# A change to a kernel

A Trainium2 kernel in raw Bass for eight cores. Each change is traced through the code before it is run; then its result is given, and at the end why.

## The inputs

The reference program's inputs, by name, type and shape, before any split over the cores:

~~~text
x: float32 [4, 128, 1024]
ctx_2048: float32 [4, 2048, 1024]
mask_BxSxS2_ff0: float32 [4, 128, 2048]
L0_xattn_Wq: float32 [1024, 1024]
L0_xattn_bq: float32 [1024]
L0_xattn_Wk: float32 [1024, 1024]
L0_xattn_bk: float32 [1024]
L0_xattn_Wv: float32 [1024, 1024]
L0_xattn_bv: float32 [1024]
L0_attn_Wq: float32 [1024, 1024]
L0_attn_Wk: float32 [1024, 1024]
L0_attn_Wv: float32 [1024, 1024]
L0_attn_Wo: float32 [1024, 1024]
L0_attn_rms_w: float32 [1024]
L0_ffn_w_gate: float32 [4096, 1024]
L0_ffn_w_up: float32 [4096, 1024]
L0_ffn_w_down: float32 [1024, 4096]
L0_ffn_ln_weight: float32 [4096]
~~~

## The kernel

This version passes the check below. Parts that the changes do not touch are left out, as marked.

~~~python
import math
from contextlib import ExitStack
import numpy as np
import concourse.bass as bass
from concourse import mybir
ALU = mybir.AluOpType
ACT = mybir.ActivationFunctionType
F32 = mybir.dt.float32
BF16 = mybir.dt.bfloat16
FP8 = mybir.dt.float8e4
I16 = mybir.dt.int16
AX = mybir.AxisListType
CORES = 8
NB = 4
P = 128
OWN = NB * P // CORES
E = 1024
EB = E // P
# ... lines 19 to 21 left out
BT = 512 // P
VT = KO // P
I = 4096
IH = I // 2
IC = IH // 512
NH = 16
HD = E // NH
# ... lines 29 to 33 left out
ULK = 3 * EB + VT
ULQ, ULV, UWO = ULK + 8, ULK + 16, ULK + 24
UNITS = ULK + 32
LOADS = [*UC[0:2], *UQ, *UC[2:4], *UK[0:4], *UC[4:8], *UK[4:8], *UC[8:12], *UV[0:4], *UC[12:], *UV[4:8], *range(ULK, UNITS)]
R, RL = 8, 4
# ... lines 39 to 48 left out
SLOT, TURN, LAST = ring_slots()
# ... lines 50 to 59 left out
ROUNDED = {"exp": 2, "keys": (4, 5, 6, 8), "merged": 12, "maximum": 15, "context": NG, "values": UP + 10,
           "decay": UP + 9, "scores": UP + 15, "norm": UP + 15, "output": DOWN,
           "hidden": DOWN + 3}
TERNARY = {"keys": (3, 4, 5, 7), "merged": 9, "maximum": 12, "context": NG, "values": UP + 8,
           "decay": UP + 8, "scores": UP + 10, "output": DOWN, "exp": 2, "hidden": DOWN + 2}
# ... lines 65 to 72 left out
def dma_order():
    before = list(zip(GATE_BEFORE + UP_BEFORE + DOWN_BEFORE, FFN_ORDER))
    order = []
    for n in range(UNITS + 1):
        order += [("f", f) for b, f in before if b == n]
        order += [("a", k) for k in LOADS[n:n + 1]]
    return order
ORDER = dma_order()
MASK_AFTER = (UC[3], UC[3], UC[7], UC[11])
def rounds_on_act(r):
# ... lines 83 to 89 stand in the diff
        def at(name, kib, shape, dt):
            return nc.alloc_sbuf_tensor_at(name, shape, dt, offset=base + int(kib * KIB))
        def f_room(f):
# ... lines 93 to 98 left out
        raw = [at(f"ffn_raw{f}", f_room(f), [P, 2048], F32) for f in range(NF)]
        w16 = [at(f"w16_{f}", f_room(f), [P, 2, 2048], I16)[:, :, 0:1024] for f in range(NF)]
        tern = [at(f"tern{f}", f_room(f - f % NG + f % NG // 4) + (2, 6, 0, 4)[f % 4], [P, 2, 1024], FP8) for f in range(DOWN)]
        tern += [at(f"tern{f}", f_room(f), [P, 2, 2048], BF16)[:, :, 0:1024] for f in range(DOWN, NF)]
        ring = [at(f"ring{s}", 128 + 4 * s, [P, 1024], F32) for s in range(R)]
        keysT = at("keysT", 188, [P, EB, 512], F32)
        x = at("x", 160, [P, E], F32)
        xT = at("xT", 164, [P, EB, P], F32)
        vnew = at("vnew", 32, [P, E], F32)
        stage = at("stage", 172, [P, E], F32)
        ktok = at("ktok", 172, [P, E], F32)
        qT = at("qT", 176, [P, EB, P], F32)
        pT = at("pT", 180, [P, BT, P], F32)
        junk = at("junk", 186, [P, 2048], FP8)
# ... lines 113 to 130 stand in the diff
        xqT = at("xqT", 184, [P, EB, OWN], BF16)
        hq16 = at("hq16", 24, [P, IH], I16)
        hqb = at("hqb", 28, [P, IH], BF16)
        hqT = at("hqT", 160, [P, IH // P, P], BF16)
        at_small = [204 * KIB]
        def small(name, shape, dt=F32):
            n = int(np.prod(shape[1:])) * (2 if dt in (BF16, I16) else 4)
            t = at(name, at_small[0] / KIB, shape, dt)
            at_small[0] += (n + 31) // 32 * 32
            return t
        ident = small("ident", [P, P])
# ... lines 142 to 155 stand in the diff
        rsum = small("rsum", [P, KB])
# ... lines 157 to 178 stand in the diff
            return ps[0:rows, b:b + 2, :].rearrange("p b c -> p (b c)")
        def sem(name):
            return es.enter_context(nc.semaphore(name))
        x_landed = sem("x_landed")
        ident_landed = sem("ident_landed")
# ... lines 184 to 186 left out
        rot_landed = sem("rot_landed")
        decay_landed = sem("decay_landed")
        wrms_landed = sem("wrms_landed")
        lnw_landed = sem("lnw_landed")
        ring_landed = [sem(f"ring_landed{s}") for s in range(R)]
        ffn_landed = [sem(f"ffn_landed{s}") for s in range(NG)]
        out_landed = sem("out_landed")
# ... lines 194 to 199 stand in the diff
        unit_used = sem("unit_used")
        tx_done = sem("tx_done")
        tq_done = sem("tq_done")
# ... lines 203 to 206 left out
        own_done = sem("own_done")
# ... lines 208 to 211 left out
        to_done = sem("to_done")
# ... lines 213 to 227 left out
        exp_done = sem("exp_done")
        alpha_done = sem("alpha_done")
        pT_ready = sem("pT_ready")
# ... lines 231 to 237 stand in the diff
        lqT_done = sem("lqT_done")
        v_act, v_dve = sem("v_act"), sem("v_dve")
        a_evac = sem("a_evac")
# ... lines 241 to 248 stand in the diff
        abs_act, abs_dve = sem("abs_act"), sem("abs_dve")
        tot_ready = sem("tot_ready")
        scales = sem("scales")
# ... lines 252 to 263 left out
        y_done = sem("y_done")
        def wait_unit(eng, k):
            eng.wait_ge(ring_landed[SLOT[k]], 16 * TURN[k])
# ... lines 267 to 272 left out
        def _(sp):
            sp.dma_start(x[:], x_in).then_inc(x_landed, 16)
            sp.dma_start(ident[:], ident_in).then_inc(ident_landed, 16)
            def source(k):
                for first, units in enumerate((UQ, UK, UV)):
                    if k in units:
                        return wx[EB * first + units.index(k)]
                return ctx[UC.index(k)] if k < ULK else wl[k - ULK]
            for kind, n in ORDER:
                if kind == "a":
                    if LAST[n] is not None:
                        sp.wait_ge(unit_used, LAST[n] + 1)
                    sp.dma_start(ring[SLOT[n]][:], source(n)).then_inc(ring_landed[SLOT[n]], 16)
                else:
                    m, u = divmod(n, NG)
                    if m == 1 and u < 2:
                        sp.wait_ge(scores_done, KB)
                    elif m == 1 and u < FIRST_UP + 1:
                        sp.wait_ge(pv_done, 1)
                    elif m == 1:
                        sp.wait_ge(ternary, u + 1)
                    elif m == 2 and u < OVER_UP:
                        sp.wait_ge(ternary, UP + FIRST_UP + u + 1)
                    elif m == 2 and u < OVER_UP + 2:
                        sp.wait_ge(unit_used, UNITS)
                    elif m == 2:
                        sp.wait_ge(gate_done, u - OVER_UP - 1)
                    sp.dma_start(raw[n][:], wf[n]).then_inc(ffn_landed[n % NG], 16)
                if (kind, n) == ("a", UQ[-1]):
                    sp.dma_start(bias[:], bqk).then_inc(bias_landed, 16)
                for b, mark in enumerate(MASK_AFTER):
                    if (kind, n) == ("a", mark):
                        if b >= 2:
                            sp.wait_ge(pt_done, b - 1)
                        sp.dma_start(sc[:, b % 2, :], mask[:, 512 * b:512 * b + 512]).then_inc(mask_landed[b % 2], 16)
                if (kind, n) == ("a", UV[-1]):
# ... lines 309 to 322 stand in the diff
            nc.gpsimd.memset(ones[:], 1.0).then_inc(consts_made, 1)
# ... lines 324 to 333 stand in the diff
                    pool.wait_ge(rstd_ready, n)
                nc.gpsimd.tensor_scalar(vpe[:], v, scale, eps, ALU.mult, ALU.add).then_inc(pchain, 1)
                pool.wait_ge(pchain, n + 2)
                nc.gpsimd.tensor_tensor(rstd[:, n:n + 1], vpe[:], mhalf[:], ALU.pow).then_inc(rstd_ready, 1)
        @block.scalar
        def _(act):
            done = {"abs": 0, "round": 0, "sums": 0}
# ... lines 341 to 345 left out
            def sum_abs(upto):
                for f in FFN_ORDER[done["abs"]:upto]:
                    if sums_on_act(f):
                        wait_ffn(act, f)
                        done["sums"] += 1
                        junk_free(abs_act, done["sums"])
                        nc.scalar.activation(junk[:], raw[f][:], ACT.Abs, accum_out=absacc[:, f:f + 1],
                                             saturate=False).then_inc(abs_act, 1)
                done["abs"] = max(done["abs"], upto)
            def round_weights(upto):
                for r in range(done["round"], upto):
# ... lines 357 to 360 left out
                    nc.scalar.activation(w16[r], raw[r][:].rearrange("p (h c) -> p h c", h=2), ACT.Copy, scale=wscale[:, m:m + 1]).then_inc(round_act, 1)
                done["round"] = max(done["round"], upto)
            def take_tokens(n):
                act.wait_ge(tx_done, 2 * n + 1)
                nc.scalar.copy(xT[:, 0:4, :].rearrange("p c t -> p (c t)"), ps[:, 4, :]).then_inc(xT_act, 1)
            def take_keys(t, b=4):
                cols = slice(t % BT * P, t % BT * P + P)
                act.wait_ge(keys_transposed, 2 * t + 1)
                if t < VT:
                    ins = nc.scalar.copy(keysT[:, 0:4, cols], ps[:, b, :].rearrange("p (c t) -> p c t", c=4))
                else:
                    for c in range(4):
                        ins = nc.scalar.activation(keysT[:, c, cols], ps[:, 4, c * P:(c + 1) * P], ACT.Identity,
                                                   bias=bias[:, EB + c:EB + c + 1])
# ... lines 375 to 378 left out
            act.wait_ge(unit_used, UQ[-1] + 1)
            nc.scalar.copy(stage[:, 0:512], ps[:, 2, :]).then_inc(q_act, 1)
# ... lines 381 to 387 left out
            for b in range(KB):
# ... lines 389 to 392 left out
                nc.scalar.activation(sc[:, b % 2, :], sc[:, b % 2, :], ACT.Exp, bias=negmax[:, b:b + 1],
                                     accum_out=rsum[:, b:b + 1]).then_inc(exp_done, 1)
                if b:
                    nc.scalar.activation(alpha[:, b:b + 1], kmax[:, b - 1:b], ACT.Exp, bias=negmax[:, b:b + 1]).then_inc(alpha_done, 1)
                if b == 1:
                    act.wait_ge(unit_used, UK[-1] + 1)
                    nc.scalar.copy(ktok[:, 0:512], ps[:, 0, :]).then_inc(k_act, 1)
# ... lines 400 to 406 left out
                        take_keys(BT * (b + 1) + j)
                        if b == MEAN_BLOCK:
                            round_weights(ROUNDED["keys"][j])
# ... lines 410 to 416 stand in the diff
            act.wait_ge(ltk_done, 1)
# ... lines 418 to 440 stand in the diff
            for ic in range(IC):
# ... lines 442 to 452 stand in the diff
                if ic >= 2:
                    act.wait_ge(hw_done, ic - 1)
                    act.wait_ge(hsq_done, ic - 1)
                act.wait_ge(gate_done, ic + 1)
                nc.scalar.activation(hid[:, ic % 2, :], ps[:, ic, :], ACT.Silu, scale=scg[:]).then_inc(silu_done, 1)
# ... lines 458 to 460 left out
                nc.scalar.activation(junk[:, 0:512], hid[:, ic % 2, :], ACT.Square,
                                     accum_out=hss[:, ic:ic + 1], saturate=False).then_inc(hsq_done, 1)
            round_weights(ROUNDED["hidden"])
            for m in (0, 2):
                cols = slice(512 * m, 512 * m + 512)
                act.wait_ge(hscale_done, 1)
                nc.scalar.activation(hq16[:, cols], hw[:, cols], ACT.Copy, scale=hsc[:]).then_inc(hq16_act, 1)
            act.wait_ge(thq_done, 1)
            nc.scalar.copy(hqT[:, 0:8, :].rearrange("p c t -> p (c t)"), ps[:, 3, :].bitcast(BF16)).then_inc(hqT_act, 1)
# ... lines 470 to 472 left out
        def _(dve):
            count = [0]
            done = {"abs": 0, "round": 0}
            def link(ins):
                count[0] += 1
                ins.then_inc(chain, 1)
                dve.wait_ge(chain, count[0])
            def sum_abs(upto):
                for f in FFN_ORDER[done["abs"]:upto]:
                    if not sums_on_act(f):
                        wait_ffn(dve, f)
                        nc.vector.tensor_reduce(absacc[:, f:f + 1], raw[f][:], AX.X, ALU.add,
                                                apply_absolute_value=True).then_inc(abs_dve, 1)
                done["abs"] = max(done["abs"], upto)
            def mean_sum(m):
# ... lines 488 to 491 left out
                nc.vector.tensor_reduce(tot[:, m:m + 1], absacc[:, NG * m:NG * m + NG], AX.X, ALU.add).then_inc(tot_ready, 1)
            def mean_take(m):
                dve.wait_ge(mean_done, m + 1)
                link(nc.vector.tensor_scalar(wmean[:, m:m + 1], ps[:, MEAN_BANK[m], 0:1], 1.0 / (I * E), 1e-5,
                                             ALU.mult, ALU.max))
# ... lines 497 to 503 left out
            def make_ternary(upto):
                for r in range(done["round"], upto):
                    m, n = divmod(r, NG)
                    scale = wscale[:, m:m + 1]
# ... lines 508 to 518 left out
            def layer_stats(src):
                for h in range(2):
                    ins = nc.vector.bn_stats(stats[:, h, :], src[:, 512 * h:512 * h + 512])
                link(ins)
                nc.vector.bn_aggr(mv[:], stats[:].rearrange("p h s -> p (h s)")).then_inc(var_ready, 1)
# ... lines 524 to 526 left out
            def take_tokens(n):
                dve.wait_ge(tx_done, 2 * n + 2)
                nc.vector.tensor_copy(xT[:, 4:8, :].rearrange("p c t -> p (c t)"), ps[:, 5, :]).then_inc(xT_dve, 1)
            dve.wait_ge(x_landed, 16)
            layer_stats(x)
            dve.wait_ge(ident_landed, 16)
            nc.vector.tensor_copy(identb[:], ident[:]).then_inc(consts_made, 1)
            normalise(stage[:], x[:], 0).then_inc(normed, 1)
            take_tokens(0)
            def take_keys(t, b=4):
                cols = slice(t % BT * P, t % BT * P + P)
# ... lines 538 to 547 left out
            dve.wait_ge(unit_used, UQ[-1] + 1)
            nc.vector.tensor_copy(stage[:, 512:E], ps[:, 3, :]).then_inc(q_dve, 1)
# ... lines 550 to 556 left out
            for b in range(KB):
# ... lines 558 to 564 left out
                link(nc.vector.tensor_reduce(kmax[:, b:b + 1], block_sc, AX.X, ALU.max))
                if b:
                    link(nc.vector.tensor_tensor(kmax[:, b:b + 1], kmax[:, b:b + 1], kmax[:, b - 1:b], ALU.max))
                nc.vector.tensor_scalar(negmax[:, b:b + 1], kmax[:, b:b + 1], -1.0, None, ALU.mult).then_inc(max_done, 1)
                if b == 1:
                    dve.wait_ge(unit_used, UK[-1] + 1)
                    nc.vector.tensor_copy(ktok[:, 512:E], ps[:, 1, :]).then_inc(k_dve, 1)
# ... lines 572 to 574 left out
                if b == KB - 1:
                    make_ternary(TERNARY["maximum"])
                    dve.wait_ge(bv_landed, 16)
                    dve.wait_ge(unit_used, UV[-1] + 1)
                    for h in range(2):
                        half = slice(512 * h, 512 * h + 512)
                        nc.vector.tensor_tensor(vnew[:, half], ps[:, h, :], vnew[:, half], ALU.add).then_inc(vnew_done, 1)
                dve.wait_ge(pt_done, b + 1)
                nc.vector.tensor_copy(pT[:].rearrange("p c t -> p (c t)"), ps[:, 7, :]).then_inc(pT_ready, 1)
                if b < KB - 1:
# ... lines 585 to 588 left out
                    dve.wait_ge(unit_used, UC[BT * b + BT - 1] + 1)
                    if b:
                        dve.wait_ge(alpha_done, b)
                        dve.wait_ge(merged, b)
                        nc.vector.scalar_tensor_tensor(octx[:], octx[:], alpha[:, b:b + 1], pair(2), ALU.mult, ALU.add).then_inc(merged, 1)
                    else:
                        nc.vector.tensor_copy(octx[:], pair(2)).then_inc(merged, 1)
# ... lines 596 to 599 left out
            for b in range(1, KB):
                before = rsum[:, 0:1] if b == 1 else den[:, b - 1:b]
                link(nc.vector.scalar_tensor_tensor(den[:, b:b + 1], before, alpha[:, b:b + 1], rsum[:, b:b + 1], ALU.mult, ALU.add))
            link(nc.vector.reciprocal(rinv[:, 0:1], den[:, KB - 1:KB]))
            link(nc.vector.tensor_tensor(rinv[:, 1:2], rinv[:, 0:1], alpha[:, KB - 1:KB], ALU.mult))
            dve.wait_ge(merged, KB - 1)
            link(nc.vector.scalar_tensor_tensor(x[:], octx[:], rinv[:, 1:2], x[:], ALU.mult, ALU.add))
            make_ternary(TERNARY["context"])
            dve.wait_ge(pv_done, 1)
            for h in range(2):
                cols = slice(512 * h, 512 * h + 512)
                nc.vector.scalar_tensor_tensor(x[:, cols], ps[:, 2 + h, :], rinv[:, 0:1], x[:, cols],
                                               ALU.mult, ALU.add).then_inc(x_added, 1)
            dve.wait_ge(x_added, 2)
# ... lines 614 to 643 stand in the diff
            dve.wait_ge(unit_used, UWO)
            nc.vector.tensor_copy(vtok[:, 512:E], ps[:, 1, :]).then_inc(v_dve, 1)
            make_ternary(TERNARY["decay"])
            dve.wait_ge(decay_landed, 16)
            for par in range(2):
                dve.wait_ge(a_done, par + 1)
# ... lines 650 to 679 stand in the diff
            dve.wait_ge(lnb_done, IC)
            sum_abs(SUMMED["products"])
            def hidden(ic):
                cols = slice(512 * ic, 512 * ic + 512)
                dve.wait_ge(up_done, ic + 1)
                dve.wait_ge(silu_done, ic + 1)
                nc.vector.scalar_tensor_tensor(hid[:, ic % 2, :], ps[:, 4 + ic, :], scu[:], hid[:, ic % 2, :],
                                               ALU.mult, ALU.mult).then_inc(hid_done, 1)
# ... lines 688 to 690 left out
                nc.vector.tensor_tensor(hw[:, cols], hid[:, ic % 2, :], lnb[:, cols], ALU.mult).then_inc(hw_done, 1)
                dve.wait_ge(hw_done, ic + 1)
                return nc.vector.tensor_reduce(hmax[:, ic:ic + 1], hw[:, cols], AX.X, ALU.max, apply_absolute_value=True)
# ... lines 694 to 698 left out
            link(ins)
            nc.vector.tensor_reduce(hst[:, 1:2], hmax[:], AX.X, ALU.max)
            dve.wait_ge(hsq_done, IC)
            nc.vector.tensor_reduce(hst[:, 0:1], hss[:], AX.X, ALU.add).then_inc(hst_ready, 1)
            dve.wait_ge(swap_done, 1)
            dve.wait_ge(hst_ready, 1)
            nc.vector.tensor_tensor(hsum[:], hst[:, 0:1], ps[:, 1, 0:1], ALU.add).then_inc(var_ready, 1)
            link(nc.vector.tensor_tensor(amax[:, 1:2], hst[:, 1:2], ps[:, 1, 1:2], ALU.max))
            round_ahead(ROUNDED_ON_DVE[2][0])
            dve.wait_ge(rstd_ready, 5)
            link(nc.vector.tensor_scalar(amax[:, 1:2], amax[:, 1:2], rstd[:, 4:5], 1e-5, ALU.mult, ALU.max))
            link(nc.vector.reciprocal(s127[:, 1:2], amax[:, 1:2]))
            nc.vector.scalar_tensor_tensor(hsc[:], s127[:, 1:2], 127.0, rstd[:, 4:5], ALU.mult, ALU.mult).then_inc(hscale_done, 1)
            dve.wait_ge(hscale_done, 1)
            for m in (1, 3):
                cols = slice(512 * m, 512 * m + 512)
                nc.vector.tensor_scalar(hq16[:, cols], hw[:, cols], hsc[:], 127.0, ALU.mult, ALU.min).then_inc(hq16_dve, 1)
            for m in range(4):
                cols = slice(512 * m, 512 * m + 512)
# ... lines 718 to 721 left out
                nc.vector.tensor_scalar(hqb[:, cols], hq16[:, cols], -128.0, 127.0, ALU.max, ALU.min).then_inc(hq_done, 1)
            make_ternary(TERNARY["hidden"])
            dve.wait_ge(thq_done, 2)
# ... lines 725 to 733 stand in the diff
                pe.wait_ge(normed, n + 1)
                for c in range(EB):
                    ins = nc.tensor.transpose(ps[:, 4 + c // 4, (c % 4) * P:(c % 4 + 1) * P],
                                              stage[:, c * P:(c + 1) * P], ident[:])
# ... lines 738 to 741 left out
            def project(units, b, chunks, lhs):
                for c in chunks:
                    wait_unit(pe, units[c])
                    for h in range(2):
# ... lines 746 to 751 stand in the diff
                    if c % 4 == 3:
                        ins.then_inc(done, 1)
            def transpose_keys(t, b=4):
# ... lines 755 to 762 left out
                transpose_features(ring[SLOT[UC[t]]] if t < VT else ktok, b, keys_transposed)
            def scores(b):
                pe.wait_ge(keysT_act, BT * (b + 1))
                pe.wait_ge(keysT_dve, BT * (b + 1))
                for c in range(EB):
                    ins = nc.tensor.matmul(ps[:, 6, :], qT[:, c, :], keysT[:, c, :], start=(c == 0), stop=(c == EB - 1))
                ins.then_inc(scores_done, 1)
            def block_values(b):
                pe.wait_ge(exp_done, b + 1)
                for c in range(BT):
                    ins = nc.tensor.transpose(ps[:, 7, c * P:(c + 1) * P], sc[:, b % 2, c * P:(c + 1) * P], ident[:])
                ins.then_inc(pt_done, 1)
                for c in range(BT):
# ... lines 776 to 784 left out
                    values = ring[SLOT[UC[t]]] if t < VT else vnew
# ... lines 786 to 788 left out
                    if t < VT:
                        ins.then_inc(unit_used, 1)
# ... lines 791 to 795 left out
            pe.wait_ge(ident_landed, 16)
# ... lines 797 to 799 left out
            project(UQ, 2, range(EB), xT)
# ... lines 801 to 809 left out
            for b, (units, chunks) in enumerate(((UK, range(0, 4)), (UK, range(4, 8)), (UV, range(0, 4)), (UV, range(4, 8)))):
# ... lines 811 to 813 left out
                if units is UV and chunks[0] == 0:
                    pe.wait_ge(k_act, 1)
                    pe.wait_ge(k_dve, 1)
                project(units, 0, chunks, xT)
                if b == MEAN_BLOCK:
                    pe.wait_ge(scales, 1)
# ... lines 820 to 841 stand in the diff
            pe.wait_ge(lqT_done, 1)
            pe.wait_ge(scales, 2)
            for par in range(2):
                rows = slice(HD * par, HD * par + HD)
                for hp in range(NH // 2):
                    ins = nc.tensor.matmul(ps[:, (5, 2)[par], hp * OWN:(hp + 1) * OWN], lkT[rows, hp, :], lqT[rows, hp, :],
                                           start=True, stop=True)
                ins.then_inc(a_done, 1)
# ... lines 850 to 880 stand in the diff
                for c in range(EB):
                    f = first + 4 * ic + c // 2
                    pe.wait_ge(ternary, f + 1)
                    for t in range(2):
                        ins = nc.tensor.matmul(ps[OWN * t:OWN * t + OWN, b + ic, :], xqT[:, c, :],
                                               tern[f][:, c % 2, 512 * t:512 * t + 512], start=(c == 0), stop=(c == EB - 1))
                ins.then_inc(done, 1)
            pe.wait_ge(lnb_done, IC)
            for ic in range(IC):
# ... lines 890 to 896 stand in the diff
                pe.wait_ge(hq_done, 2 * m + 2)
                for c in range(8):
                    j = 8 * m + c
                    ins = nc.tensor.transpose(ps[:, 3 + m, :].bitcast(BF16)[:, c * P:(c + 1) * P], hqb[:, j * P:(j + 1) * P], identb[:])
# ... lines 901 to 903 left out
            for ib in range(I // P):
# ... lines 905 to 907 left out
                for h in range(2):
                    ins = nc.tensor.matmul(ps[OWN * h:OWN * h + OWN, 2, :], hqT[:, j, OWN * t:OWN * t + OWN], tern[f][:, ib % 2, 512 * h:512 * h + 512],
                                           start=(ib == 0), stop=(ib == I // P - 1))
            ins.then_inc(down_done, 1)
def _constants(half):
    own = np.arange(OWN * half, OWN * half + OWN)
    order = np.concatenate([own, np.arange(OWN * (1 - half), OWN * (1 - half) + OWN)])
    freq = (1.0 / 1024.0) ** np.linspace(0.0, 1.0, HD // 4, dtype=np.float32)
    freq = np.concatenate([freq.astype(np.float32), np.zeros(HD // 4, np.float32)])
    theta = order.astype(np.float32)[:, None] * freq[None, :]
# ... lines 918 to 923 stand in the diff
    diff = own[None, :] - order[:, None]
# ... lines 925 to 931 stand in the diff
        for ic in range(IC):
            rows[t, ic, ic, t] = 1.0
    return rows.reshape(2 * IC, IC * P)
def kernel(**inputs):
    import concourse.bacc as _bacc
    from concourse.bass_utils import run_bass_kernel_spmd as _run
    a = {k: np.asarray(v) for k, v in inputs.items()}
    ctx = a["ctx_2048"]
    def rows(w_io):
        return w_io.reshape(EB, P, E)
    def hidden_units(w):
        return w.reshape(2, IC, 512, EB // 2, 2, P).transpose(1, 3, 5, 4, 0, 2).reshape(NG, P, 2048)
    down = a["L0_ffn_w_down"].T.reshape(NG, 2, P, E).transpose(0, 2, 1, 3).reshape(NG, P, 2048)
    shared = {
        "wx": np.concatenate([rows(a[f"L0_xattn_W{n}"].T) for n in "qkv"]),
        "bqk": np.concatenate([a[f"L0_xattn_b{n}"].reshape(EB, P) for n in "qk"]).T,
        "bv": a["L0_xattn_bv"],
        "wl": np.concatenate([rows(a[f"L0_attn_W{n}"]) for n in "kqvo"]),
        "wf": np.concatenate([hidden_units(a["L0_ffn_w_gate"]), hidden_units(a["L0_ffn_w_up"]), down]),
        "lnw_in": np.stack([a["L0_ffn_ln_weight"].reshape(2 * IC, 512), _spread()], axis=1),
        "rmsw": a["L0_attn_rms_w"].reshape(EB, P).T,
        "ident_in": np.eye(P, dtype=np.float32),
# ... lines 954 to 973 stand in the diff
        maps.append({k: one[k] if k in one else shared[k] for k in names})
    nc = _bacc.Bacc("TRN2", target_bir_lowering=False, num_devices=CORES)
    args = [nc.dram_tensor(k, maps[0][k].shape, F32, kind="ExternalInput").ap() for k in names]
    out = nc.dram_tensor("out", (OWN, E), F32, kind="ExternalOutput").ap()
    build(nc, *args, out)
    r = _run(nc, maps, core_ids=list(range(CORES)))
    return np.stack([np.concatenate([r.results[2 * b]["out"], r.results[2 * b + 1]["out"]]) for b in range(NB)])
~~~

## The check

Each version is built for the chip and then run in the instruction-level simulator with its race detector on. The run must end, and the outputs must be finite and agree with the reference within bounds. A version can fail by a data race, a semaphore race, a deadlock, NaN or inf, wrong values, a read of memory that it has not written, or a refusal by the build. The simulator fills memory that was never written with NaN and refuses most reads of bytes that still belong to an earlier tile. The race detector takes semaphore waits and drains, with what follows from them, as order. Queue order serves between TensorE's matmuls and transposes, except in the row-tile case below; on another engine it does not order a compute instruction's write after an earlier compute instruction's read, whatever the distance. It also counts as data races, when nothing orders them, two engines on one PSUM bank and 32-partition quadrant, reads included; two matmuls from different row tiles of one tiling mode into one bank and quadrant; and two Pool instructions in which different Q7 cores both read or both write the same 16 partitions, the cores being counted from each operand's start partition. A wait on an engine's compute instruction covers its earlier compute instructions. Most reads of SBUF or PSUM bytes last written under another tensor's name are refused, padding included.

## Change 1, to the kernel above

~~~diff
--- before.py
+++ after.py
@@ -83,7 +83,7 @@
     return r % NG not in ROUNDED_ON_DVE[r // NG]
 def sums_on_act(f):
     return f % NG not in SUMMED_ON_DVE[f // NG]
-def build(nc, x_in, mask, ctx, wx, bqk, bv, wl, wf, lnw_in, rmsw, rot_cos, rot_sin, decay, ident_in, swap_in, out):
+def build(nc, x_in, mask, ctx, wx, bqk, bv, wl, wf, lnw_in, rmsw, rot_in, decay, ident_in, swap_in, out):
     es = ExitStack()
     with es:
         base = (nc.sbuf_base + 31) // 32 * 32
@@ -113,18 +113,18 @@
         octx = at("octx", 168, [P, E], F32)
         sc = at("sc", 182, [P, 2, 512], F32)
         rot1 = at("rot1", 180, [P, E], F32)
-        otok = at("otok", 164, [P, E], F32)
+        otok = at("otok", 164, [P, E // 2], F32)
         asb = at("asb", 160, [P, 2, 512], F32)
-        xd = at("xd", 168, [P, E], F32)
+        xd = at("xd", 168, [P, E // 2], F32)
         rot2 = at("rot2", 172, [P, E], F32)
-        oT = at("oT", 172, [P, EB, P], F32)
+        oT = at("oT", 172, [P, EB, OWN], F32)
         lkT = at("lkT", 176, [P, EB, P], F32)
         vtok = at("vtok", 180, [P, E], F32)
         lqT = at("lqT", 184, [P, EB, OWN], F32)
-        xn3 = at("xn3", 160, [P, E], F32)
+        xn3 = at("xn3", 160, [P, E // 2], F32)
         hw = at("hw", 160, [P, IH], F32)
-        xq16 = at("xq16", 172, [P, E], I16)
-        xqb = at("xqb", 174, [P, E], BF16)
+        xq16 = at("xq16", 172, [P, E // 2], I16)
+        xqb = at("xqb", 174, [P, E // 2], BF16)
         hid = at("hid", 172, [P, 2, 512], F32)
         lnw = at("lnw", 164, [2 * IC, 2, 512], F32)
         lnb = at("lnb", 176, [P, IH], F32)
@@ -142,14 +142,11 @@
         swap = small("swap", [P, P])
         identb = small("identb", [P, P], BF16)
         ones = small("ones", [P, P])
-        cosT = small("cosT", [P, HD])
-        sinT = small("sinT", [P, HD])
+        rot = small("rot", [P, 4, HD])
         bias = small("bias", [P, 2 * EB])
         wrms = small("wrms", [P, EB])
-        mhalf = small("mhalf", [P, 1])
         stats = small("stats", [P, 2, 6])
         mv = small("mv", [P, 2])
-        vpe = small("vpe", [P, 1])
         rstd = small("rstd", [P, 5])
         kmax = small("kmax", [P, KB])
         negmax = small("negmax", [P, KB])
@@ -157,22 +154,17 @@
         alpha = small("alpha", [P, KB])
         den = small("den", [P, KB])
         rinv = small("rinv", [P, 2])
-        ssq = small("ssq", [P, 1])
         absacc = small("absacc", [P, NF])
         tot = small("tot", [P, 3])
         wmean = small("wmean", [P, 3])
         wscale = small("wscale", [P, 3])
         amax = small("amax", [P, 2])
         s127 = small("s127", [P, 2])
-        isx = small("isx", [P, 1])
-        scg = small("scg", [P, 1])
-        scu = small("scu", [P, 1])
         hss = small("hss", [P, IC])
         hmax = small("hmax", [P, IC])
         hst = small("hst", [P, 2])
-        hsum = small("hsum", [P, 1])
-        hsc = small("hsc", [P, 1])
-        yscale = small("yscale", [P, 1])
+        scalars = small("scalars", [P, 10])
+        mhalf, vpe, ssq, ssum, isx, scg, scu, hsum, hsc, yscale = (scalars[:, n:n + 1] for n in range(10))
         assert base + at_small[0] <= nc.sbuf_usable_end, (base + at_small[0], nc.sbuf_usable_end)
         ps = es.enter_context(nc.psum_tensor("ps", [P, 8, 512], F32))
         def pair(b, rows=P):
@@ -194,6 +186,10 @@
         consts_made = sem("consts_made")
         var_ready = sem("var_ready")
         ssq_ready = sem("ssq_ready")
+        ssum_ready = sem("ssum_ready")
+        xstats_ready = sem("xstats_ready")
+        xmax_ready = sem("xmax_ready")
+        xswap_done = sem("xswap_done")
         rstd_ready = sem("rstd_ready")
         chain = sem("chain")
         pchain = sem("pchain")
@@ -231,7 +227,7 @@
         merged = sem("merged")
         vnew_done = sem("vnew_done")
         x_added = sem("x_added")
-        xd_act, xd_dve = sem("xd_act"), sem("xd_dve")
+        xd_act = sem("xd_act")
         krot_done = sem("krot_done")
         qrot_done = sem("qrot_done")
         lkT_act, lkT_dve = sem("lkT_act"), sem("lkT_dve")
@@ -241,8 +237,6 @@
         o_act, o_dve = sem("o_act"), sem("o_dve")
         oT_act, oT_dve = sem("oT_act"), sem("oT_dve")
         xscale_done = sem("xscale_done")
-        xd_kept = sem("xd_kept")
-        xq16_done = sem("xq16_done")
         xq_done = sem("xq_done")
         xqT_done = sem("xqT_done")
         lnb_done = sem("lnb_done")
@@ -309,14 +303,13 @@
                     sp.wait_ge(ternary, FIRST_UP + 1)
                     sp.dma_start(vnew[:], bv.partition_broadcast(P)).then_inc(bv_landed, 16)
                 if (kind, n) == ("a", UC[8]):
-                    sp.dma_start(cosT[:], rot_cos).then_inc(rot_landed, 16)
-                    sp.dma_start(sinT[:], rot_sin).then_inc(rot_landed, 16)
+                    sp.dma_start(rot[:].rearrange("p k d -> p (k d)"), rot_in).then_inc(rot_landed, 16)
                     sp.dma_start(swap[:], swap_in).then_inc(ident_landed, 16)
                     sp.dma_start(wrms[:], rmsw).then_inc(wrms_landed, 16)
             sp.wait_ge(y_done, 1)
             for h in range(2):
                 sp.dma_start(out[:, 512 * h:512 * h + 512],
-                             xd[OWN * h:OWN * h + OWN, 0:512]).then_inc(out_landed, 16)
+                             xd[OWN * h:OWN * h + OWN, :]).then_inc(out_landed, 16)
             sp.wait_ge(out_landed, 32)
         @block.gpsimd
         def _(pool):
@@ -324,10 +317,10 @@
             nc.gpsimd.memset(mhalf[:], -0.5).then_inc(pchain, 1)
             pool.wait_ge(pchain, 1)
             for n, (v, scale, eps) in enumerate([(mv[:, 1:2], 1.0, 1e-5), (mv[:, 1:2], 1.0, 1e-5),
-                                                 (ssq[:], 1.0 / E, 1e-5), (mv[:, 1:2], 1.0, 1e-5),
+                                                 (ssum[:], 1.0 / E, 1e-5), (mv[:, 1:2], 1.0, 1e-5),
                                                  (hsum[:], 1.0 / I, 1e-6)]):
                 if n == 2:
-                    pool.wait_ge(ssq_ready, 1)
+                    pool.wait_ge(ssum_ready, 1)
                 else:
                     pool.wait_ge(var_ready, n + 1 if n < 2 else n)
                 if n:
@@ -410,7 +403,7 @@
             round_weights(ROUNDED["context"])
             take_tokens(1)
             act.wait_ge(own_done, 1)
-            nc.scalar.copy(xd[:, 0:512], ps[:, 6, :]).then_inc(xd_act, 1)
+            nc.scalar.copy(xd[:], ps[:, 6, :]).then_inc(xd_act, 1)
             round_weights(NG)
             act.dma_start(asb[:], decay).then_inc(decay_landed, 16)
             sum_abs(DOWN)
@@ -418,23 +411,27 @@
             nc.scalar.copy(lkT[:, 0:4, :].rearrange("p c t -> p (c t)"), ps[:, 6, :]).then_inc(lkT_act, 1)
             round_weights(ROUNDED["values"])
             act.wait_ge(ltq_done, 1)
-            nc.scalar.copy(lqT[:].rearrange("p c t -> p (c t)"), ps[:, 4, :]).then_inc(lqT_done, 1)
+            nc.scalar.copy(lqT[:].rearrange("p (h j) t -> p j h t", h=2), ps[:, 4, :].rearrange("p (j h t) -> p j h t", j=4, h=2)).then_inc(lqT_done, 1)
             act.wait_ge(unit_used, UWO)
             nc.scalar.copy(vtok[:, 0:512], ps[:, 0, :]).then_inc(v_act, 1)
             round_weights(ROUNDED["scores"])
             act.wait_ge(o_done, 1)
-            nc.scalar.copy(otok[:, 0:512], ps[:, 6, :]).then_inc(o_act, 1)
+            nc.scalar.copy(otok[:, 0:256], ps[:, 6, 0:256]).then_inc(o_act, 1)
             junk_free(ssq_ready, 1)
+            act.wait_ge(o_act, 1)
             act.wait_ge(o_dve, 1)
-            nc.scalar.activation(junk[:, 0:E], pair(6), ACT.Square, accum_out=ssq[:],
+            nc.scalar.activation(junk[:, 0:512], otok[:], ACT.Square, accum_out=ssq[:],
                                  saturate=False).then_inc(ssq_ready, 1)
             round_weights(ROUNDED["norm"])
             act.wait_ge(to_done, 1)
             act.wait_ge(wrms_landed, 16)
-            for c in range(4):
-                ins = nc.scalar.activation(oT[:, c, :], ps[:, 4, c * P:(c + 1) * P], ACT.Copy, scale=wrms[:, c:c + 1])
+            for j in range(2):
+                for h in range(2):
+                    c = 4 * h + j
+                    ins = nc.scalar.activation(oT[:, c, :], ps[:, 4, j * P + h * OWN:j * P + h * OWN + OWN], ACT.Copy, scale=wrms[:, c:c + 1])
             ins.then_inc(oT_act, 1)
             act.wait_ge(to_done, 2)
+            act.wait_ge(ssq_ready, 1)
             act.dma_start(lnw[:], lnw_in).then_inc(lnw_landed, 16)
             round_weights(ROUNDED["output"])
             sum_abs(SUMMED["output"])
@@ -442,11 +439,9 @@
                 act.wait_ge(spread_done, ic + 1)
                 nc.scalar.copy(lnb[:, 512 * ic:512 * ic + 512], ps[:, 4 + ic, :]).then_inc(lnb_done, 1)
             sum_abs(SUMMED["residual"])
-            act.wait_ge(xscale_done, 1)
-            nc.scalar.activation(xq16[:, 0:512], xn3[:, 0:512], ACT.Copy, scale=s127[:, 0:1]).then_inc(xq16_done, 1)
             act.wait_ge(txq_done, 1)
-            nc.scalar.copy(xqT[:].rearrange("p c t -> p (c t)"), ps[:, 2, 0:256].bitcast(BF16)).then_inc(xqT_done, 1)
-            nc.scalar.copy(xd[OWN:P, 0:512], xd[OWN:P, 512:E]).then_inc(xd_kept, 1)
+            nc.scalar.copy(xqT[:].rearrange("p (h j) t -> p j h t", h=2),
+                           ps[:, 2, 0:256].bitcast(BF16).rearrange("p (j h t) -> p j h t", j=4, h=2)).then_inc(xqT_done, 1)
             sum_abs(SUMMED["tokens"])
             act.wait_ge(scg_ready, 1)
             for ic in range(IC):
@@ -614,30 +609,27 @@
             layer_stats(x)
             normalise(stage[:], x[:], 1).then_inc(normed, 1)
             take_tokens(1)
-            dve.wait_ge(own_done, 1)
-            nc.vector.tensor_copy(xd[:, 512:E], ps[:, 7, :]).then_inc(xd_dve, 1)
-            def rotate(dst, b, rows):
-                heads = "p (h d) -> p h d"
+            def rotate(dst, src, k, heads):
+                cols = slice(0, heads * HD)
+                whole = "p (h d) -> p h d"
                 halves = "p (h s d) -> p h s d"
-                table = [rows, NH, HD]
-                src = pair(b, rows)
-                nc.vector.tensor_tensor(rot1[0:rows].rearrange(heads, h=NH), src.rearrange(heads, h=NH),
-                                        cosT[0:rows].unsqueeze(1).broadcast_to(table), ALU.mult)
+                nc.vector.tensor_tensor(rot1[:, cols].rearrange(whole, h=heads), src.rearrange(whole, h=heads),
+                                        rot[:, k, :].unsqueeze(1).broadcast_to([P, heads, HD]), ALU.mult)
                 for s in range(2):
                     d = slice(32 * s, 32 * s + 32)
-                    ins = nc.vector.tensor_tensor(dst[0:rows].rearrange(halves, h=NH, s=2)[:, :, s, :],
-                                                  src.rearrange(halves, h=NH, s=2)[:, :, 1 - s, :],
-                                                  sinT[0:rows, d].unsqueeze(1).broadcast_to([rows, NH, 32]), ALU.mult)
+                    ins = nc.vector.tensor_tensor(dst[:, cols].rearrange(halves, h=heads, s=2)[:, :, s, :],
+                                                  src.rearrange(halves, h=heads, s=2)[:, :, 1 - s, :],
+                                                  rot[:, k + 1, d].unsqueeze(1).broadcast_to([P, heads, 32]), ALU.mult)
                 link(ins)
-                return nc.vector.tensor_tensor(dst[0:rows], dst[0:rows], rot1[0:rows], ALU.add)
+                return nc.vector.tensor_tensor(dst[:, cols], dst[:, cols], rot1[:, cols], ALU.add)
             make_ternary(NG)
-            dve.wait_ge(rot_landed, 32)
+            dve.wait_ge(rot_landed, 16)
             dve.wait_ge(unit_used, ULQ)
-            rotate(rot2, 0, P).then_inc(krot_done, 1)
+            rotate(rot2, pair(0), 0, NH).then_inc(krot_done, 1)
             dve.wait_ge(ltk_done, 2)
             nc.vector.tensor_copy(lkT[:, 4:8, :].rearrange("p c t -> p (c t)"), ps[:, 7, :]).then_inc(lkT_dve, 1)
             dve.wait_ge(unit_used, ULV)
-            rotate(rot2, 2, OWN).then_inc(qrot_done, 1)
+            rotate(rot2, ps[:, 2, :], 2, NH // 2).then_inc(qrot_done, 1)
             mean_sum(1)
             mean_take(1)
             make_ternary(TERNARY["values"])
@@ -650,30 +642,41 @@
                 nc.vector.tensor_tensor(asb[:, par, :], ps[:, (5, 2)[par], :], asb[:, par, :], ALU.mult).then_inc(a_evac, 1)
             make_ternary(TERNARY["scores"])
             dve.wait_ge(o_done, 1)
-            nc.vector.tensor_copy(otok[:, 512:E], ps[:, 7, :]).then_inc(o_dve, 1)
+            nc.vector.tensor_copy(otok[:, 256:512], ps[:, 7, 0:256]).then_inc(o_dve, 1)
             dve.wait_ge(to_done, 2)
             dve.wait_ge(wrms_landed, 16)
-            for c in range(4, EB):
-                ins = nc.vector.tensor_scalar(oT[:, c, :], ps[:, 3, (c - 4) * P:(c - 3) * P], wrms[:, c:c + 1], None, ALU.mult)
+            for j in range(2, 4):
+                for h in range(2):
+                    c = 4 * h + j
+                    ins = nc.vector.tensor_scalar(oT[:, c, :], ps[:, 3, (j - 2) * P + h * OWN:(j - 2) * P + h * OWN + OWN],
+                                                  wrms[:, c:c + 1], None, ALU.mult)
             ins.then_inc(oT_dve, 1)
+            dve.wait_ge(ssq_ready, 1)
+            dve.wait_ge(xswap_done, 1)
+            nc.vector.tensor_tensor(ssum[:], ssq[:], ps[:, 7, 0:1], ALU.add).then_inc(ssum_ready, 1)
             make_ternary(TERNARY["output"])
             sum_abs(SUMMED["output"])
             dve.wait_ge(unit_used, UNITS)
             dve.wait_ge(rstd_ready, 3)
-            link(nc.vector.scalar_tensor_tensor(xd[:], pair(0), rstd[:, 2:3], xd[:], ALU.mult, ALU.add))
-            layer_stats(xd)
+            dve.wait_ge(xd_act, 1)
+            link(nc.vector.scalar_tensor_tensor(xd[:], ps[:, 0, :], rstd[:, 2:3], xd[:], ALU.mult, ALU.add))
+            nc.vector.bn_stats(stats[:, 0, :], xd[:]).then_inc(xstats_ready, 1)
+            dve.wait_ge(xswap_done, 2)
+            link(nc.vector.tensor_copy(stats[:, 1, :], ps[:, 3, 0:6]))
+            nc.vector.bn_aggr(mv[:], stats[:].rearrange("p h s -> p (h s)")).then_inc(var_ready, 1)
             dve.wait_ge(var_ready, 3)
             link(nc.vector.tensor_scalar(xn3[:], xd[:], mv[:, 0:1], None, ALU.subtract))
-            link(nc.vector.tensor_reduce(amax[:, 0:1], xn3[:], AX.X, ALU.max, apply_absolute_value=True))
+            nc.vector.tensor_reduce(amax[:, 0:1], xn3[:], AX.X, ALU.max, apply_absolute_value=True).then_inc(xmax_ready, 1)
+            dve.wait_ge(xmax_ready, 1)
+            dve.wait_ge(xswap_done, 3)
+            link(nc.vector.tensor_tensor(amax[:, 0:1], amax[:, 0:1], ps[:, 3, 0:1], ALU.max))
             dve.wait_ge(rstd_ready, 4)
             link(nc.vector.tensor_scalar(amax[:, 0:1], amax[:, 0:1], rstd[:, 3:4], 1e-5, ALU.mult, ALU.max))
             link(nc.vector.reciprocal(s127[:, 0:1], amax[:, 0:1]))
             nc.vector.scalar_tensor_tensor(s127[:, 0:1], s127[:, 0:1], 127.0, rstd[:, 3:4], ALU.mult, ALU.mult).then_inc(xscale_done, 1)
             dve.wait_ge(xscale_done, 1)
-            link(nc.vector.tensor_scalar(xq16[:, 512:E], xn3[:, 512:E], s127[:, 0:1], 127.0, ALU.mult, ALU.min))
-            nc.vector.tensor_scalar(xqb[:, 512:E], xq16[:, 512:E], -128.0, 127.0, ALU.max, ALU.min).then_inc(xq_done, 1)
-            dve.wait_ge(xq16_done, 1)
-            nc.vector.tensor_scalar(xqb[:, 0:512], xq16[:, 0:512], -128.0, 127.0, ALU.max, ALU.min).then_inc(xq_done, 1)
+            link(nc.vector.tensor_scalar(xq16[:], xn3[:], s127[:, 0:1], 127.0, ALU.mult, ALU.min))
+            nc.vector.tensor_scalar(xqb[:], xq16[:], -128.0, 127.0, ALU.max, ALU.min).then_inc(xq_done, 1)
             link(nc.vector.tensor_scalar(isx[:], amax[:, 0:1], 1.0 / 127.0, None, ALU.mult))
             nc.vector.tensor_scalar(scg[:], isx[:], wmean[:, 0:1], None, ALU.mult).then_inc(scg_ready, 1)
             link(nc.vector.tensor_scalar(scu[:], isx[:], wmean[:, 1:2], None, ALU.mult))
@@ -725,9 +728,8 @@
             nc.vector.tensor_copy(hqT[:, 8:16, :].rearrange("p c t -> p (c t)"), ps[:, 4, :].bitcast(BF16)).then_inc(hqT_dve, 1)
             link(nc.vector.tensor_scalar(yscale[:], amax[:, 1:2], 1.0 / 127.0, wmean[:, 2:3], ALU.mult, ALU.mult))
             make_ternary(NF)
-            dve.wait_ge(xd_kept, 1)
             dve.wait_ge(down_done, 1)
-            nc.vector.scalar_tensor_tensor(xd[:, 0:512], ps[:, 2, :], yscale[:], xd[:, 0:512], ALU.mult, ALU.add).then_inc(y_done, 1)
+            nc.vector.scalar_tensor_tensor(xd[:], ps[:, 2, :], yscale[:], xd[:], ALU.mult, ALU.add).then_inc(y_done, 1)
         @block.tensor
         def _(pe):
             def transpose_tokens(n):
@@ -746,6 +748,16 @@
                         ins = nc.tensor.matmul(ps[:, b + h, :], lhs[:, c, :], ring[SLOT[units[c]]][:, 512 * h:512 * h + 512],
                                                start=(c == 0), stop=(c == EB - 1))
                     ins.then_inc(unit_used, 1)
+            def project_halves(units, b, chunks, lhs):
+                for c in chunks:
+                    wait_unit(pe, units[c])
+                    for h in range(2):
+                        ins = nc.tensor.matmul(ps[OWN * h:OWN * h + OWN, b, :], lhs[:, c, 0:OWN],
+                                               ring[SLOT[units[c]]][:, 512 * h:512 * h + 512],
+                                               start=(c == 0), stop=(c == EB - 1))
+                    ins.then_inc(unit_used, 1)
+            def across(src, b, n, done):
+                nc.tensor.matmul(ps[:, b, 0:n], swap[:], src, start=True, stop=True).then_inc(done, 1)
             def transpose_features(src, b, done):
                 for c in range(EB):
                     ins = nc.tensor.transpose(ps[:, b + c // 4, (c % 4) * P:(c % 4 + 1) * P], src[:, c * P:(c + 1) * P], ident[:])
@@ -820,22 +832,20 @@
                 block_values(b)
             transpose_tokens(1)
             for h in range(2):
-                for t in range(2):
-                    ins = nc.tensor.matmul(ps[OWN * t:OWN * t + OWN, 6 + h, :], ident[:, 0:OWN], x[:, 512 * h:512 * h + 512],
-                                           start=True, stop=True)
+                ins = nc.tensor.matmul(ps[OWN * h:OWN * h + OWN, 6, :], ident[:, 0:OWN], x[:, 512 * h:512 * h + 512],
+                                       start=True, stop=True)
             ins.then_inc(own_done, 1)
             project(range(ULK, ULK + EB), 0, range(EB), xT)
-            project(range(ULQ, ULQ + EB), 2, range(EB), xT)
+            project_halves(range(ULQ, ULQ + EB), 2, range(EB), xT)
             pe.wait_ge(krot_done, 1)
             pe.wait_ge(xd_act, 1)
-            pe.wait_ge(xd_dve, 1)
             transpose_features(rot2, 6, ltk_done)
             project(range(ULV, ULV + EB), 0, range(MEAN_CHUNK), xT)
             mean_weight(1)
             project(range(ULV, ULV + EB), 0, range(MEAN_CHUNK, EB), xT)
             pe.wait_ge(qrot_done, 1)
-            for c in range(EB):
-                ins = nc.tensor.transpose(ps[:, 4, c * OWN:(c + 1) * OWN], rot2[0:OWN, c * P:(c + 1) * P], ident[0:OWN, 0:OWN])
+            for j in range(4):
+                ins = nc.tensor.transpose(ps[:, 4, j * P:(j + 1) * P], rot2[:, j * P:(j + 1) * P], ident[:])
             ins.then_inc(ltq_done, 1)
             pe.wait_ge(lkT_act, 1)
             pe.wait_ge(lkT_dve, 1)
@@ -850,31 +860,37 @@
             pe.wait_ge(a_evac, 2)
             pe.wait_ge(v_act, 1)
             pe.wait_ge(v_dve, 1)
-            for h in range(NH):
+            for g in range(NH // 2):
                 for t in range(2):
-                    ins = nc.tensor.matmul(ps[OWN * t:OWN * t + OWN, 6 + h // 8, (h % 8) * HD:(h % 8 + 1) * HD],
+                    h = g + t * (NH // 2)
+                    ins = nc.tensor.matmul(ps[OWN * t:OWN * t + OWN, 6 + g // 4, (g % 4) * HD:(g % 4 + 1) * HD],
                                            asb[:, h % 2, (h // 2) * OWN:(h // 2 + 1) * OWN], vtok[:, h * HD:(h + 1) * HD],
                                            start=True, stop=True)
             ins.then_inc(o_done, 1)
             pe.wait_ge(o_act, 1)
             pe.wait_ge(o_dve, 1)
-            for c in range(EB):
-                o = (c % 4) * P
-                ins = nc.tensor.transpose(ps[:, 4 - c // 4, o:o + P], otok[:, c * P:(c + 1) * P], ident[:])
-                if c % 4 == 3:
+            for j in range(4):
+                ins = nc.tensor.transpose(ps[:, 4 - j // 2, (j % 2) * P:(j % 2 + 1) * P], otok[:, j * P:(j + 1) * P], ident[:])
+                if j % 2 == 1:
                     ins.then_inc(to_done, 1)
+            pe.wait_ge(ident_landed, 32)
+            pe.wait_ge(ssq_ready, 1)
+            across(ssq[:], 7, 1, xswap_done)
             pe.wait_ge(oT_act, 1)
             pe.wait_ge(oT_dve, 1)
-            project(range(UWO, UWO + EB), 0, range(EB), oT)
+            project_halves(range(UWO, UWO + EB), 0, range(EB), oT)
+            pe.wait_ge(xstats_ready, 1)
+            across(stats[:, 0, :], 3, 6, xswap_done)
             pe.wait_ge(lnw_landed, 16)
             for ic in range(IC):
                 nc.tensor.matmul(ps[:, 4 + ic, :], lnw[:, 1, ic * P:(ic + 1) * P], lnw[:, 0, :],
                                  start=True, stop=True).then_inc(spread_done, 1)
+            pe.wait_ge(xmax_ready, 1)
+            across(amax[:, 0:1], 3, 1, xswap_done)
             pe.wait_ge(consts_made, 2)
-            pe.wait_ge(xq_done, 2)
-            for c in range(EB):
-                ins = nc.tensor.transpose(ps[:, 2, :].bitcast(BF16)[:, c * OWN:(c + 1) * OWN], xqb[0:OWN, c * P:(c + 1) * P],
-                                          identb[0:OWN, 0:OWN])
+            pe.wait_ge(xq_done, 1)
+            for j in range(4):
+                ins = nc.tensor.transpose(ps[:, 2, :].bitcast(BF16)[:, j * P:(j + 1) * P], xqb[:, j * P:(j + 1) * P], identb[:])
             ins.then_inc(txq_done, 1)
             pe.wait_ge(xqT_done, 1)
             def hidden_products(first, b, ic, done):
@@ -890,7 +906,6 @@
                 hidden_products(GATE, 0, ic, gate_done)
                 hidden_products(UP, 4, ic, up_done)
             mean_weight(2)
-            pe.wait_ge(ident_landed, 32)
             pe.wait_ge(hst_ready, 1)
             nc.tensor.matmul(ps[:, 1, 0:2], swap[:], hst[:], start=True, stop=True).then_inc(swap_done, 1)
             for m in range(2):
@@ -918,6 +933,8 @@
     cos, sin = np.cos(theta), np.sin(theta)
     rot_cos = np.concatenate([cos, cos], axis=1).astype(np.float32)
     rot_sin = np.concatenate([sin, -sin], axis=1).astype(np.float32)
+    twice = np.concatenate([np.arange(OWN), np.arange(OWN)])
+    rot = np.concatenate([rot_cos, rot_sin, rot_cos[twice], rot_sin[twice]], axis=1)
     start = 2.0 ** (-2.0 ** (-(math.log2(NH) - 3)))
     slopes = np.array([start * start ** i for i in range(NH)], np.float32)
     r = np.exp(-slopes)
@@ -925,7 +942,7 @@
     decay = np.zeros((P, 2, NH // 2, OWN), np.float32)
     for h in range(NH):
         decay[:, h % 2, h // 2, :] = np.where(diff >= 0, r[h] ** np.maximum(diff, 0).astype(np.float32), 0.0)
-    return order, rot_cos, rot_sin, decay.reshape(P, 2, 512)
+    return order, rot, decay.reshape(P, 2, 512)
 def _spread():
     rows = np.zeros((2, IC, IC, 2, OWN), np.float32)
     for t in range(2):
@@ -954,20 +971,19 @@
         "swap_in": np.roll(np.eye(P, dtype=np.float32), P // 2, axis=1),
     }
     shared = {k: np.ascontiguousarray(v, dtype=np.float32) for k, v in shared.items()}
-    names = ["x_in", "mask", "ctx", "wx", "bqk", "bv", "wl", "wf", "lnw_in", "rmsw", "rot_cos", "rot_sin", "decay",
+    names = ["x_in", "mask", "ctx", "wx", "bqk", "bv", "wl", "wf", "lnw_in", "rmsw", "rot_in", "decay",
              "ident_in", "swap_in"]
     maps = []
     for core in range(CORES):
         b, half = divmod(core, 2)
-        order, rot_cos, rot_sin, decay = _constants(half)
+        order, rot, decay = _constants(half)
         old = ctx[b, :KO, :]
         mask = a["mask_BxSxS2_ff0"][b][order]
         one = {
             "x_in": a["x"][b][order],
             "mask": np.concatenate([mask[:, :KO], mask[:, KO:][:, order]], axis=1),
             "ctx": old.reshape(VT, P, E),
-            "rot_cos": rot_cos,
-            "rot_sin": rot_sin,
+            "rot_in": rot,
             "decay": decay,
         }
         one = {k: np.ascontiguousarray(v, dtype=np.float32) for k, v in one.items()}
~~~

### Trace

1. The hunks in order.
- `build` takes `rot_in`.
- `otok`, `xd`, `xn3`, `xq16`, `xqb` halve to 512 columns; `oT` becomes `[P, EB, OWN]`.
- `rot` replaces two tables; ten `[P,1]` names become columns of `scalars`.
- Semaphores `ssum_ready`, `xstats_ready`, `xmax_ready`, `xswap_done` arrive; `xd_dve`, `xd_kept`, `xq16_done` go.
- SP: one rotation DMA, `xd` stored whole. Pool: index 2 uses `ssum`.
- ACT: `xd` from bank 6, `lqT` and `xqT` permuted, `otok` and Square narrowed, `oT` in four pieces.
- DVE: `rotate` generalised, halved evacuations, three merges with swapped PSUM columns.
- PE: `project_halves`, `across`, full-width transposes, heads split over partitions.
- Host: `rot` of 256 columns.

2. Small space, from 204 KiB. `ident`, `swap`, `ones` take 1536 bytes, `identb` 256, `rot` 1024: 2816. `bias` 64, `wrms` 32, `stats` 64, `mv` 32, `rstd` 32: 3040. Six tensors from `kmax` to `rinv`, 32 each if KB is at most 8: 3232. `absacc` with NF = 48 takes 192: 3424. Five from `tot` to `s127`: 3584. `hss`, `hmax`, `hst`: 3680. `scalars`, 40 padded to 64: 3744. The Trainium skill's SBUF page gives about 208 KiB usable, so 4096 less the base's rounding covers it. The growth is 288 bytes.

3. Rotation. `rot_in` is `[128, 4*64]`: cos, sin, then both at `twice`, rows 0..63 repeated. Keys use k = 0, queries k = 2, sine at k+1. Query partition 64h+t holds own token t, and row t of the table is that token. Is a wait short? One DMA adds 16 and `rot_landed` waits for 16. The second rotation overwrites `rot2` and `rot1`; `ltk_done` 2 comes from PE transposes behind `krot_done`, so the first addition and the PE reads are over.

4. Query layout. `project_halves` writes bank 2, partitions 0–63 for columns 0–511 and 64–127 for 512–1023. Do the two `start` flags clear each other? The skill's PSUM page puts the zero region at bank times written quadrants; quadrants 0–1 and 2–3 are disjoint. Transpose j puts half h, token t at bank 4 column 128j+64h+t. ACT's view `p j h t` stores it at chunk 4h+j. For j = 1, h = 1 that is chunk 5, features 640–767: 512+128. Correct. Scores then overwrite bank 2 only after `qrot_done`, which the ltq transposes awaited.

5. Own residual. PE places x columns 512h.. on partitions 64h.. of bank 6; ACT copies all 512 columns. Bank 6 is next written by the rot2 transposes, behind `pe.wait_ge(xd_act, 1)`. The removed `xd_dve` guarded a copy that no longer exists; bank 7 has no new reader there. DVE acquires `xd_act` before its first read of `xd`.

6. Heads. For g = 0, t = 0 and 1: heads 0 and 8, bank 6 columns 0–63, partitions 0 and 64. For g = 7: heads 7 and 15, bank 7, columns 192–255. Each bank holds 256 columns. ACT fills `otok` 0–255 from bank 6, DVE 256–511 from bank 7. Every group is a single matmul, so a later `start` in the bank clears bits that nobody needs. Square waits for `o_act` and `o_dve` before reading all 512.

7. Transposed outputs. j = 0, 1 go to bank 4, j = 2, 3 to bank 3, with `to_done` after j = 1 and 3. ACT writes chunks 0, 4, 1, 5; DVE 2, 6, 3, 7; together all eight, each with its `wrms` column. Bank 4's old reader signalled `lqT_done`.

8. RMS sum. `across(ssq[:], 7, 1, xswap_done)` follows `ident_landed` 32, `ssq_ready` and `o_dve`, so `swap`, `ssq` and bank 7 are settled. DVE waits for `ssq_ready` and `xswap_done` 1, then adds one SBUF and one PSUM input. Pool reads `ssum` after `ssum_ready`. Rolling by 64 is its own transpose, so the other half arrives. Does the earlier DVE wait close a cycle? This `across` needs `ssq`, which needs only `o_act`, `o_dve` and ACT work; Square stands before `round_weights(ROUNDED["norm"])`, so the wait adds no rounding demand. DVE's `oT` pieces come before it. No cycle.

9. `lnw` at 164–168 KiB covers `otok` at 164–166. Could the DMA overwrite it under Square's read? ACT now waits for `ssq_ready` as well as `to_done` 2, so both readers are finished.

10. Output projection: bank 0 was last read for `vtok`, and PE waited for `v_act` and `v_dve`. Two halves in separate quadrants accumulate over eight chunks. `unit_used` rises once a chunk, on the second matmul, so SP's counts hold.

11. Layer statistics. `bn_stats` covers 512 columns and raises `xstats_ready`; PE sends six values to bank 3, whose old reader raised `oT_dve`. DVE copies them to `stats[:, 1, :]`, links, then aggregates 1024 elements. `var_ready` runs 1, 2, 3, and `hsum` makes 4; Pool's n = 3 waits for 3, n = 4 for 4.

12. PE's spread now sits behind `xstats_ready`. Does that stall ACT, which waits on `spread_done`, while DVE needs ACT? DVE reaches `bn_stats` after ternaries to DOWN; ACT's `round_weights(ROUNDED["output"])`, also DOWN, precedes its wait on `spread_done`. `sum_abs` on DVE stands before `wait_ge(unit_used, UNITS)` as it did. Spread writes bank 7 after the `ssum` addition has read it, since `xstats_ready` is later on DVE and a wait on a compute instruction covers that engine's earlier compute instructions.

13. Maximum. `xmax_ready` lies after the copy out of bank 3, so the third `across` cannot collide. DVE waits for `xswap_done` 3 before rewriting `amax`, hence after PE's read. Only PE raises `xswap_done`, in order 1, 2, 3. Both halves obtain the same `amax`, so `s127`, `scg` and `yscale` agree.

14. Quantised tokens. `xq16` at 172 follows PE's last read of `oT`, by `unit_used` UNITS. One `xq_done` increment matches the wait for 1. Four transposes fill 512 bf16, the 256 words ACT views; the permutation is that of step 4. `hid` reuses 172 after `gate_done`, behind `txq_done`. Gate products reach banks 0–3 only after DVE's bank 0 and 3 reads and `xqT_done`.

15. End. `down` already writes half h at partitions 64h of bank 2; `xd` matches, and the store takes 64 rows by 512 for each half. `scalars` columns are written and read under one name, and each column keeps its old producer and wait.

16. Unseen lines (`junk_free`, `wait_ffn`, `MEAN_BANK`) are not altered. The riskiest access is the exchange through bank 3, used by `oT`, statistics and maximum in turn; `oT_dve`, `xstats_ready` and `xmax_ready` close it. No failure was reached, so the forecast is a pass.

Verdict before the run: it passes the check (chance of passing: 86 in 100).

### Result

The version passed the check. It also gave the right result on a Trainium2 chip.

## Why change 1 passed

A near version failed with a data race:

~~~text
RaceCondition: Single-core race (core 0)
WRITE(lnw_226) without proper synchronization with prior op READ(otok_213) which is Activation instruction #91, but this WRITE is only synchronized with Activation instructions through #90. The current op is SDMA packets on HWDGE queue of Activation (qActDynamicHW) engines 0,1,2,3,4,5,6,7 (#1 on engine 0).
Prior Instruction I-725 : ACT Activation wait:S[o_dve]>=1 out=[dt.float8e4@junk_209_set:[[2048, 128], [1, 512]], dt.float32@scalars_257_set+2:[[10, 128], [1, 1]]] in=[dt.float32@otok_213_set:[[512, 128], [1, 512]], 0, 1, 0] func=ActivationFunctionType.Square  update:S[ssq_ready]++1
[cut]
~~~

From that version to this one (the hunks that bear on the fault; 5 others are left out):

~~~diff
--- before.py
+++ after.py
@@ -432,4 +432,5 @@
             ins.then_inc(oT_act, 1)
             act.wait_ge(to_done, 2)
+            act.wait_ge(ssq_ready, 1)
             act.dma_start(lnw[:], lnw_in).then_inc(lnw_landed, 16)
             round_weights(ROUNDED["output"])
~~~

The place that could most easily have broken is the reuse of 164–168 KiB. `lnw` is 4096 bytes there, and `otok` now fills 164–166 KiB. The change made Square read SBUF: `nc.scalar.activation(junk[:, 0:512], otok[:], ACT.Square`. In the kernel before the change it read `pair(6)` in PSUM, so ACT had no read of `otok` there to outrun.

Here `act.wait_ge(ssq_ready, 1)` stands before `act.dma_start(lnw[:], lnw_in)`, and Square raises `ssq_ready` on completion. The PE transposes, the other readers, are covered by `act.wait_ge(to_done, 2)`.

The near version lacked only that wait at this place. Its message names the pair: the `lnw` write, a DMA on ACT's queue, against Square's `otok` read, I-725. That read is ACT instruction #91, and the write was ordered only through #90. `to_done` depends on `o_act` and `o_dve`, not on Square; #90 is likely the `otok` copy.

The deciding rule is the check's: off TensorE, semaphore waits and drains, with what follows from them, order an engine's later write after its earlier compute read, and queue order does not. The message applies it to a DMA issued by the same engine.

This version also gave the right result on the chip. The near version on a chip: not run.

The trace in hindsight. The forecast was right. Step 9 decided it: it asked about `lnw` over `otok` and named the wait whose absence the near version's message reports.

Step 13 is false in "so `s127`, `scg` and `yscale` agree": `yscale` reads `amax[:, 1:2]`, built from `hst`, while the third exchange merges `amax[:, 0:1]`.

Step 15 is false in "each column keeps its old producer and wait": nine names are old and `ssum` is new; `ssq` now goes to PE and DVE, and Pool waits for `ssum_ready`.

Step 8's "needs only `o_act`, `o_dve` and ACT work" passes over `junk_free(ssq_ready, 1)`, whose body is left out; step 16 only notes it unaltered. The pass settles that doubt for the build and this run.

To carry over. When an instruction's input moves from PSUM to an SBUF buffer, look for a later DMA that reuses that address, and check that it waits for this reader's own completion, even when the same engine issues the DMA.
